# A change to a kernel

A Trainium2 kernel in raw Bass. Each change is traced through the code before it is run; then its result is given, and at the end why.

## The inputs

The reference program's inputs, by name, type and shape:

~~~text
x: float32 [16, 256, 256]
ctx_1024: float32 [16, 256, 256]
L0_attn_Wq: float32 [256, 256]
L0_attn_Wk: float32 [256, 256]
L0_attn_Wv: float32 [256, 256]
L0_attn_Wb: float32 [256, 16]
L0_attn_Wo: float32 [256, 256]
L0_attn_Wfd: float32 [256, 16]
L0_attn_bfd: float32 [16]
L0_attn_Wsd: float32 [256, 16]
L0_attn_bsd: float32 [16]
L0_attn_Wtf1: float32 [16, 8]
L0_attn_btf1: float32 [8]
L0_attn_Wtf2: float32 [8, 1]
L0_attn_btf2: float32 [1]
L0_xattn_wq: float32 [256, 256]
L0_xattn_wk: float32 [256, 256]
L0_xattn_wv: float32 [256, 256]
L0_xattn_wo_w: float32 [256, 256]
L0_xattn_wo_b: float32 [256]
L0_ffn_in_proj_w: float32 [4, 768, 256]
L0_ffn_in_proj_b: float32 [4, 768]
L0_ffn_out_proj_w: float32 [4, 256, 256]
L0_ffn_out_proj_b: float32 [4, 256]
L0_ffn_ln1_w: float32 [4, 256]
L0_ffn_ln1_b: float32 [4, 256]
L0_ffn_lin1_w: float32 [4, 1024, 256]
L0_ffn_lin1_b: float32 [4, 1024]
L0_ffn_lin2_w: float32 [4, 256, 1024]
L0_ffn_lin2_b: float32 [4, 256]
L0_ffn_ln2_w: float32 [4, 256]
L0_ffn_ln2_b: float32 [4, 256]
L0_ffn_gate_w: float32 [4, 256]
L0_ffn_gate_b: float32 [4]
L1_attn_W_qkv: float32 [256, 768]
L1_xattn_igate_kernel: float32 [768, 4]
L1_xattn_igate_bias: float32 [4]
L1_xattn_fgate_kernel: float32 [768, 4]
L1_xattn_fgate_bias: float32 [4]
L1_xattn_outnorm_scale: float32 [256]
L1_ffn_gate_w: float32 [32, 256]
L1_ffn_gate_bias: float32 [32]
L1_ffn_expert_gate: float32 [32, 128, 256]
L1_ffn_expert_up: float32 [32, 128, 256]
L1_ffn_expert_down: float32 [32, 256, 128]
L1_ffn_shared_gate: float32 [256, 256]
L1_ffn_shared_up: float32 [256, 256]
L1_ffn_shared_down: float32 [256, 256]
~~~

## The kernel

This version passes the check below. Parts that the changes do not touch are left out, as marked.

~~~python
from contextlib import ExitStack
import concourse.bass as bass
from concourse import mybir
F32 = mybir.dt.float32
BF16 = mybir.dt.bfloat16
U32 = mybir.dt.uint32
F32R = mybir.dt.float32r
ALU = mybir.AluOpType
ACT = mybir.ActivationFunctionType
AX = mybir.AxisListType
P = 128
BATCH, SEQ, DIM = 16, 256, 256
HEADS, HD = 16, 16
KT = DIM // P
PAIRS = BATCH // 2
TILES = 4
TOK = TILES * P
WINDOW = 64
EXPERTS0, DFF = 4, 1024
FB = DFF // P
EXPERTS1, INNER = 32, 128
ALL_EXPERTS = EXPERTS1 + 2
LN_EPS = 1e-5
MASKED = -1e30
FAR = -3e38
UNITS = 2 * HEADS
QUADS = UNITS // 4
PROBS = 6
BLOCKS = HEADS // 2
class Signal:
    def __init__(self, ctx, nc, name, per, base=0):
        self.sem = ctx.enter_context(nc.semaphore(name))
        self.per = per
        self.base = base
    def __call__(self, it, k):
        return self.sem, it * self.per + (self.base + k)
    def after(self, iterations, per=None):
        later = Signal.__new__(Signal)
        later.sem, later.per, later.base = self.sem, self.per if per is None else per, self.base + iterations * self.per
        return later
def build(nc, d, out):
    with ExitStack() as ctx:
        def sb(name, shape, dt=F32):
            return ctx.enter_context(nc.sbuf_tensor(name, shape, dt))
        def signal(name, per, base=0):
            return Signal(ctx, nc, name, per, base)
        PS = ctx.enter_context(nc.psum_tensor("PS", [P, 8, 512], F32))
        xs = {n: nc.dram_tensor(f"scratch_{n}", (32 * P, DIM), F32).ap() for n in ("x2", "x3", "x5")}
        xsT = {n: nc.dram_tensor(f"scratch_{n}T", (DIM, 32 * P), F32).ap() for n in ("x2", "x3", "x5")}
        route_dram = nc.dram_tensor("scratch_route", (32 * P, ALL_EXPERTS), F32).ap()
        identity = sb("identity", [P, P])
        identity16 = sb("identity16", [P, P], BF16)
        ones = sb("ones", [P, P])
        after = sb("after", [P, P])
# ... lines 55 to 65 left out
        cT = sb("cT", [P, KT, TOK])
        qT = sb("qT", [P, KT, TOK])
        kT = sb("kT", [P, KT, TOK])
        q_high, q_low, k_high, k_low = (sb(n, [P, KT, TOK], F32R) for n in ("q_high", "q_low", "k_high", "k_low"))
        stack_q = sb("stack_q", [P, 2, 4, P], F32R)
        stack_k = sb("stack_k", [P, 2, 4, P], F32R)
        pick_head = sb("pick_head", [P, HEADS, P], F32R)
        V1 = sb("V1", [P, TILES, HEADS, 32])
        prob = sb("prob", [P, PROBS, 2, SEQ])
        neg_max = sb("neg_max", [P, 2, HEADS])
        max_split = sb("max_split", [P, 2, P], F32R)
        maxT = sb("maxT", [P, 2, SEQ], F32R)
        inv_sum = sb("inv_sum", [P, 2, 2, HEADS])
        o = sb("o", [P, TILES, DIM])
# ... lines 80 to 92 left out
        dve_chain = ctx.enter_context(nc.semaphore("dve_chain"))
        pool_chain = ctx.enter_context(nc.semaphore("pool_chain"))
        links = {}
        def link(eng, chain, ins):
            links[eng] = links.get(eng, 0) + 1
            ins.then_inc(chain, 1)
            eng.wait_ge(chain, links[eng])
        def restart(eng, chain):
            eng.sem_clear(chain)
            links[eng] = 0
        def tokens(t):
            return slice(t * P, (t + 1) * P)
        def attention_signals():
            return {k: signal(f"att_{k}", n) for k, n in
                    (("input", 1), ("high", KT), ("low", KT), ("stacked", 2 * BLOCKS), ("q", BLOCKS), ("k", BLOCKS),
                     ("scores", UNITS), ("max", UNITS), ("maxsplit", 2), ("maxturned", 2), ("maxT", 2),
                     ("scoresT", UNITS), ("exp", UNITS), ("pv", QUADS), ("outT", 2), ("outturned", 2), ("normed", 2))}
        def stack_bank(n):
            return 2 + n % 6
        def pe_attention(pe, it, a, mask):
            def stack(g):
                if g % 4 == 0:
                    pe.wait_ge(*a["low"](it, g // 4 + 1))
                for n in (2 * g, 2 * g + 1):
                    if g >= 3:
                        pe.wait_ge(*a[("q", "k")[n % 2]](it, g - 2))
                    high, low, place = ((q_high, q_low, stack_q), (k_high, k_low, stack_k))[n % 2]
                    bank = stack_bank(n)
                    pe.matmul(PS[:, bank, :], place[:, 0, g % 4, :], high[:, g // 4, :], start=True, stop=False)
                    pe.matmul(PS[:, bank, :], place[:, 1, g % 4, :], low[:, g // 4, :], start=False, stop=True)\
                        .then_inc(a["stacked"].sem, 1)
            def scores(n):
                s, h = n // HEADS, n % HEADS
                g, r = h // 2, 64 * (h % 2)
                if n >= 2:
                    pe.wait_ge(*a["max"](it, n - 1))
                if mask is not None:
                    pe.matmul(PS[:, h % 2, :], identity16[:, :], mask[:, :, :], start=True, stop=False)
                for qt in range(2):
                    last = pe.matmul(PS[:, h % 2, qt * SEQ:(qt + 1) * SEQ],
                                     stacked_q[r:r + 64, g, s * SEQ + qt * P:s * SEQ + (qt + 1) * P],
                                     stacked_k[r:r + 64, g, s * SEQ:(s + 1) * SEQ], start=(mask is None),
                                     stop=(mask is None or qt == 1))
                last.then_inc(a["scores"].sem, 1)
            def scores_t(n):
                s, h = n // HEADS, n % HEADS
                g, r = h // 2, 64 * (h % 2)
                bank = 2 + h % 2
                if n >= 2:
                    pe.wait_ge(*a["exp"](it, n - 1))
                if mask is not None:
                    pe.matmul(PS[:, bank, :], identity16[:, :], mask[:, :, :], start=True, stop=False)
                pe.matmul(PS[:, bank, :].rearrange("p (k q) -> p k q", k=2), pick_head[r:r + 64, h, :],
                          maxT[r:r + 64, s, :].unsqueeze(1).to_broadcast([64, 2, SEQ]), start=(mask is None), stop=False)
                for kt in range(2):
                    last = pe.matmul(PS[:, bank, kt * SEQ:(kt + 1) * SEQ],
                                     stacked_k[r:r + 64, g, s * SEQ + kt * P:s * SEQ + (kt + 1) * P],
                                     stacked_q[r:r + 64, g, s * SEQ:(s + 1) * SEQ], start=False, stop=(kt == 1))
                last.then_inc(a["scoresT"].sem, 1)
            def values(quad):
                pe.wait_ge(*a["exp"](it, 4 * quad + 4))
                for kt in range(2):
                    for n in range(4 * quad, 4 * quad + 4):
                        s, h = n // HEADS, n % HEADS
                        last = pe.matmul(PS[32 * (h % 4):32 * (h % 4) + 32, 4 + 2 * s + h // 8,
                                            (h // 4 % 2) * SEQ:(h // 4 % 2 + 1) * SEQ],
                                         V1[:, 2 * s + kt, h, :], prob[:, n % PROBS, kt, :], start=(kt == 0), stop=(kt == 1))
                last.then_inc(a["pv"].sem, 1)
            def turn_max(s):
                pe.wait_ge(*a["maxsplit"](it, s + 1))
                for qt in range(2):
                    last = pe.transpose(PS[:, 4 + 2 * s, qt * P:(qt + 1) * P],
                                        max_split[:, qt, :].bitcast(F32), identity[:, :])
                last.then_inc(a["maxturned"].sem, 1)
            def turn_out(s):
                pe.wait_ge(*a["outT"](it, s + 1))
                for qt in range(2):
                    for g in range(4):
                        last = pe.transpose(PS[:, 4 + 2 * s + qt, g * P:(g + 1) * P],
                                            outT[:, g, qt * P:(qt + 1) * P], identity[:, :])
                last.then_inc(a["outturned"].sem, 1)
            for g in range(BLOCKS + 2):
                if g < BLOCKS:
                    stack(g)
                if g >= 2:
                    pe.wait_ge(*a["k"](it, g - 1))
                    scores(2 * g - 4)
                    scores(2 * g - 3)
            turn_max(0)
            scores(HEADS)
            scores(HEADS + 1)
            pe.wait_ge(*a["maxT"](it, 1))
            for i in range(0, HEADS, 2):
                if i > 0:
                    scores(HEADS + i)
                scores_t(i)
                if i > 0:
                    scores(HEADS + i + 1)
                scores_t(i + 1)
                if i % 4 == 0 and i > 0:
                    values(i // 4 - 1)
            turn_max(1)
            values(QUADS // 2 - 1)
            pe.wait_ge(*a["maxT"](it, 2))
            for i in range(0, HEADS, 2):
                scores_t(HEADS + i)
                scores_t(HEADS + i + 1)
                if i % 4 == 0 and i > 0:
                    values(QUADS // 2 + i // 4 - 1)
                if i == 10:
                    turn_out(0)
            values(QUADS - 1)
            turn_out(1)
        def act_attention(act, it, a):
            act.wait_ge(*a["input"](it, 1))
            for ki in range(KT):
                act.activation(q_high[:, ki, :], qT[:, ki, :], ACT.Copy)
                act.activation(k_high[:, ki, :], kT[:, ki, :], ACT.Copy).then_inc(a["high"].sem, 1)
            for n in range(2 * BLOCKS):
                act.wait_ge(*a["stacked"](it, n + 1))
                dst, done = ((stacked_q, "q"), (stacked_k, "k"))[n % 2]
                act.activation(dst[:, n // 2, :], PS[:, stack_bank(n), :], ACT.Copy).then_inc(a[done].sem, 1)
            for n in range(UNITS):
                act.wait_ge(*a["scoresT"](it, n + 1))
                if n >= PROBS:
                    act.wait_ge(*a["pv"](it, (n - PROBS) // 4 + 1))
                act.activation(prob[:, n % PROBS, :, :].rearrange("p k q -> p (k q)"), PS[:, 2 + n % 2, :], ACT.Exp)\
                    .then_inc(a["exp"].sem, 1)
                if n == HEADS + 6:
                    act.wait_ge(*a["pv"](it, QUADS // 2))
                    act.activation(oT[:, :, :], PS[:, 4:6, :], ACT.Copy)\
                        .then_inc(a["outT"].sem, 1)
            act.wait_ge(*a["pv"](it, QUADS))
            act.wait_ge(*a["outturned"](it, 1))
            act.activation(oT[:, :, :], PS[:, 6:8, :], ACT.Copy)\
                .then_inc(a["outT"].sem, 1)
        def dve_attention(dve, it, a):
            for ki in range(KT):
                dve.wait_ge(*a["high"](it, ki + 1))
                dve.tensor_tensor(q_low[:, ki, :], qT[:, ki, :], q_high[:, ki, :].bitcast(F32), ALU.subtract)
                dve.tensor_tensor(k_low[:, ki, :], kT[:, ki, :], k_high[:, ki, :].bitcast(F32), ALU.subtract)\
                    .then_inc(a["low"].sem, 1)
            for n in range(UNITS):
                s, h = n // HEADS, n % HEADS
                dve.wait_ge(*a["scores"](it, n + 1))
                dve.tensor_reduce(neg_max[:, :, h], PS[:, h % 2, :].rearrange("p (q k) -> p q k", q=2),
                                  AX.X, ALU.max, negate=True).then_inc(a["max"].sem, 1)
                if h == HEADS - 1:
                    dve.wait_ge(*a["max"](it, n + 1))
                    split = max_split[:, :, :].rearrange("p q (w r) -> p q w r", w=2)
                    twice = neg_max[:, :, :].unsqueeze(2).to_broadcast([P, 2, 2, HEADS])
                    link(dve, dve_chain, dve.tensor_copy(split[:, :, :, 0:HEADS], twice))
                    dve.tensor_tensor(split[:, :, :, HEADS:32], twice, split[:, :, :, 0:HEADS].bitcast(F32), ALU.subtract)\
                        .then_inc(a["maxsplit"].sem, 1)
                    dve.wait_ge(*a["maxturned"](it, s + 1))
                    dve.tensor_copy(maxT[:, s, :], PS[:, 4 + 2 * s, 0:SEQ]).then_inc(a["maxT"].sem, 1)
            for s in range(2):
                dve.wait_ge(*a["outturned"](it, s + 1))
                heads = PS[:, 4 + 2 * s:6 + 2 * s, :].rearrange("p q (h e) -> p q h e", e=32)
                link(dve, dve_chain, dve.reciprocal(inv_sum[:, s, :, :], heads[:, :, :, HD]))
                dve.tensor_tensor(o[:, 2 * s:2 * s + 2, :].rearrange("p q (h e) -> p q h e", e=HD), heads[:, :, :, 0:HD],
                                  inv_sum[:, s, :, :].unsqueeze(3).to_broadcast([P, 2, HEADS, HD]), ALU.mult)\
                    .then_inc(a["normed"].sem, 1)
        def pe_turn(pe, src, bank, tiles=TILES):
            for t in range(tiles):
                for ki in range(KT):
                    last = pe.transpose(PS[:, bank + t // 2, ((t % 2) * 2 + ki) * P:((t % 2) * 2 + ki + 1) * P],
                                        src[:, t, ki * P:(ki + 1) * P], identity[:, :])
            return last
        def act_turned(act, dst, bank, tiles=TILES):
            for b in range(tiles // 2):
                last = act.activation(
                    dst[:, :, 2 * b * P:(2 * b + 2) * P].rearrange("p k (t j) -> p t k j", t=2),
                    PS[:, bank + b, :].rearrange("p (t k j) -> p t k j", t=2, k=2), ACT.Copy)
            return last
        def dve_stats(dve, src, ready, tiles=TILES):
            for t in range(tiles):
                ins = dve.bn_stats(stats[:, t, :], src[:, t, :])
            link(dve, dve_chain, ins)
            for t in range(tiles):
                ins = dve.bn_aggr(mv[:, t, :], stats[:, t, :])
            link(dve, dve_chain, ins)
            dve.tensor_scalar(var_eps[:, 0:tiles], mv[:, 0:tiles, 1], LN_EPS, None, ALU.add).then_inc(ready.sem, 1)
        def dve_normalise(dve, dst, src, tiles=TILES):
            for t in range(tiles):
                ins = dve.tensor_scalar(dst[:, t, :], src[:, t, :], mv[:, t, 0:1], rstd[:, t:t + 1],
                                        ALU.subtract, ALU.mult)
            return ins
        def pool_rstd(pool, it, var_ready, rstd_ready, k=1, tiles=TILES):
            pool.wait_ge(*var_ready(it, k))
            pool.tensor_tensor(rstd[:, 0:tiles], var_eps[:, 0:tiles], minus_half[:, 0:tiles], ALU.pow).then_inc(rstd_ready.sem, 1)
        attention_buffers, phase1_buffers, phase2_buffers = ExitStack(), ExitStack(), ExitStack()
        stacked_q, stacked_k = (attention_buffers.enter_context(nc.sbuf_tensor(n, [P, BLOCKS, TOK], F32R))
                                for n in ("stacked_q", "stacked_k"))
        attention_buffers.close()
        STACKED = 2 * BLOCKS * TOK
        sb1 = lambda name, shape, dt=F32: phase1_buffers.enter_context(nc.sbuf_tensor(name, shape, dt))
        big = sb1("big", [P, TILES, 512])
        kw = big[:, :, :].rearrange("p t (f d) -> p t f d", f=2)
        qk = sb1("qk", [P, TILES, 512])
# ... lines 293 to 345 left out
        mask_stage = [big[:, n, :].rearrange("p (t k) -> p t k", t=2) for n in range(2)]
        stack_stage = [qkT[:, 2 * n:2 * n + 2, :].rearrange("p n (g r) -> p n g r", g=4) for n in range(2)]
        X1_WEIGHTS = [(wqk, "wqk"), (wvg, "wvg"), (wo, "wo"), (xwq, "xwq"), (xwk, "xwk"), (xwv, "xwv"), (xwo, "xwo"),
                      (wtf1, "wtf1"), (wtf2, "wtf2"), (gate0, "gate0"), (gate0_bias, "gate0_bias"),
                      (decay_bias, "decay_bias"), (btf1, "btf1"), (btf2, "btf2"), (wo_b, "wo_b"),
                      (cosT, "cosT"), (sinT, "sinT"), (stack_stage[0], "stack_q"), (stack_stage[1], "stack_k"),
                      (qk, "pick_head"),
                      (block_diag, "block_diag"), (identity, "identity"),
                      (after, "after"), (upto, "upto"), (mask_stage[0], "window_mask"), (mask_stage[1], "causal_mask")]
        WEIGHTS1 = 16 * len(X1_WEIGHTS)
        def rows(ap, it, n):
            return ap[bass.ds(it * (n * P), n * P), :].rearrange("(t p) f -> p t f", p=P)
        def columns(ap, it, n):
            return ap[:, bass.ds(it * n * P, n * P)].rearrange("(k p) t -> p k t", p=P)
        def sp_load1(sp, it):
            sp.dma_start(xT[:, :, :], columns(d["xT"], it, TILES)).then_inc(in1.sem, 16)
            sp.dma_start(cT[:, :, :], columns(d["ctxT"], it, TILES)).then_inc(in1.sem, 16)
            sp.dma_start(x[:, :, :], rows(d["x"], it, TILES)).then_inc(in1.sem, 16)
        def sp_store1(sp, it):
            sp.wait_ge(*one["x2"](it, 1))
            sp.dma_start(rows(xs["x2"], it, TILES), y[:, :, :]).then_inc(stored1.sem, 16)
            sp.wait_ge(*one["x2T"](it, 1))
            sp.dma_start(columns(xsT["x2"], it, TILES), yT[:, :, :]).then_inc(stored1.sem, 16)
        def sp_phase1(sp):
            sp.sem_inc(stored1.sem, 32)
            for dst, name in X1_WEIGHTS:
                sp.dma_start(dst[tuple(slice(None) for _ in dst.shape)], d[name]).then_inc(weights_loaded.sem, 16)
            sp_load1(sp, 0)
            with sp.Fori(0, PAIRS - 1) as it:
                sp.wait_ge(*one["x1"](it, 1))
                sp.wait_ge(*one["kv"](it, 1))
                sp_load1(sp, it + 1)
                sp_store1(sp, it)
            sp_store1(sp, PAIRS - 1)
            sp.wait_ge(*stored1(PAIRS - 1, 32))
# ... lines 381 to 535 left out
        def dve_phase1(dve):
            dve.wait_ge(weights_loaded.sem, WEIGHTS1)
            link(dve, dve_chain, dve.memset(V1[:, :, :, :], 0.0))
            dve.memset(V1[:, :, :, HD:HD + 1], 1.0)
            for n, dst in enumerate((stack_q, stack_k)):
                dve.tensor_copy(dst[:, :, :, :], stack_stage[n])
            dve.tensor_copy(pick_head[:, :, :].rearrange("p h k -> p (h k)"),
                            qk[:, :, :].rearrange("p t f -> p (t f)"))
            dve.memset(max_split[:, :, :].bitcast(F32), 0.0)
            dve.memset(logits8[:, :, :], FAR)
            dve.tensor_scalar(nbtf1[:, :], btf1[:, :], -1.0, None, ALU.mult)
            link(dve, dve_chain, dve.tensor_scalar(nbtf2[:, :], btf2[:, :], -1.0, None, ALU.mult))
            dve.memset(eps6[:, :], 1e-6)
            dve.tensor_copy(window_mask[:, :, :], mask_stage[0])
            dve.tensor_copy(causal_mask[:, :, :], mask_stage[1])
            dve.tensor_copy(identity16[:, :], identity[:, :])
            dve.memset(mean_col[:, :], 1.0 / SEQ)
            dve.memset(minus_half[:, :], -0.5)
            dve.memset(ones[:, :], 1.0).then_inc(consts_ready.sem, 1)
            dve.wait_ge(*consts_ready(0, 1))
            with dve.Fori(0, PAIRS) as it:
                restart(dve, dve_chain)
                heads = lambda ap: ap.rearrange("p t (h e) -> p t h e", e=HD)
                spread = lambda ap: ap.unsqueeze(3).to_broadcast([P, TILES, HEADS, HD])
                dve.wait_ge(*one["qkvg"](it, 1))
                dve.tensor_tensor(gate_sb[:, :, :], PS[:, 4:8, DIM:DIM + 48],
                                  decay_bias[:, :].unsqueeze(1).to_broadcast([P, TILES, 48]),
                                  ALU.add).then_inc(one["gz"].sem, 1)
                dve.wait_ge(*one["sq"](it, 1))
                link(dve, dve_chain, dve.tensor_reduce(sumsq[:, :], big[:, :, :].rearrange("p t (h e) -> p (t h) e", e=HD),
                                                       AX.X, ALU.add))
                dve.tensor_scalar(sumsq[:, :], sumsq[:, :], 1e-24, None, ALU.max).then_inc(one["sumsq"].sem, 1)
                dve.wait_ge(*one["gexp"](it, 1))
                link(dve, dve_chain, dve.tensor_scalar(gate_exp[:, :, :], gate_exp[:, :, :], 1.0, None, ALU.add))
# ... lines 570 to 573 left out
                link(dve, dve_chain, dve.tensor_tensor(
                    qk[:, :, :].rearrange("p t (h e) -> p (t h) e", e=HD),
                    PS[:, 0:4, :].rearrange("p t (h e) -> p (t h) e", e=HD),
                    inv_norm[:, :].unsqueeze(2).to_broadcast([P, P, HD]), ALU.mult))
# ... lines 578 to 620 left out
                def rope(pa, pb, scale, dst):
                    for sign, first, second, blk in ((ALU.subtract, cosT, sinT, 0), (ALU.add, sinT, cosT, 1)):
                        dve.scalar_tensor_tensor(out=rope_a[:, :], in0=pa, scalar=scale, in1=first[:, :],
                                                 op0=ALU.mult, op1=ALU.mult)
                        link(dve, dve_chain, dve.scalar_tensor_tensor(out=rope_b[:, :], in0=pb, scalar=scale,
                                                                      in1=second[:, :], op0=ALU.mult, op1=ALU.mult))
                        link(dve, dve_chain, dve.tensor_tensor(dst[:, blk, :], rope_a[:, :], rope_b[:, :], sign))
# ... lines 628 to 669 left out
        def pool_phase1(pool):
            pool.wait_ge(weights_loaded.sem, WEIGHTS1)
            pool.wait_ge(*consts_ready(0, 1))
            with pool.Fori(0, PAIRS) as it:
                pool.wait_ge(*one["sumsq"](it, 1))
                pool.tensor_tensor(inv_norm[:, :], sumsq[:, :], minus_half[:, :], ALU.pow).then_inc(one["rnorm"].sem, 1)
                pool_rstd(pool, it, one["var"], one["rstd"])
                pool.wait_ge(*one["x1"](it, 1))
                pool.tensor_tensor(xb[:, :, :], xn[:, :, :], wo_b[:, :].unsqueeze(1).to_broadcast([P, TILES, DIM]),
                                   ALU.add).then_inc(one["x1b"].sem, 1)
                pool_rstd(pool, it, one["var"], one["rstd"], 2)
        phase1_buffers.close()
        ctx.enter_context(phase2_buffers)
        sb2 = lambda name, shape, dt=F32: phase2_buffers.enter_context(nc.sbuf_tensor(name, shape, dt))
        hT = sb2("hT", [P, 2, FB, SEQ])
        sb2("under_stacked2", [P, STACKED - 2 * FB * SEQ])
        W_QKV, W_OUT, W_UP, W_DOWN = 2 * 768 + DIM + 4, 2 * DIM + 3 * DIM, KT * DFF + FB, FB * DIM + 3 * DIM
# ... lines 687 to 700 left out
        PIECES = (("qkv", w_qkv, "f_qkv"), ("out", w_out, "f_out"), ("up", w_up, "f_up"), ("down", w_down, "f_down"))
        def sp_piece(sp, it, expert, n):
            name, dst, src = PIECES[n]
            for e in range(2):
                sp.dma_start(dst[:, e, :], d[src][bass.ds(expert[e], 1), :, :].rearrange("a p n -> p (a n)"))\
                    .then_inc(loaded2[name].sem, 16)
        def sp_experts(sp, it):
            return [sp.value_load(expert_index[0:1, bass.ds(it * 2 + e, 1)], min_val=0, max_val=EXPERTS0 - 1)
                    for e in range(2)]
        def sp_store2(sp, it):
            sp.wait_ge(*two["x3"](it, 1))
            sp.dma_start(rows(xs["x3"], it, 2), y[:, 0:2, :]).then_inc(stored2.sem, 16)
            sp.wait_ge(*two["x3T"](it, 1))
            sp.dma_start(columns(xsT["x3"], it, 2), yT[:, :, 0:SEQ]).then_inc(stored2.sem, 16)
# ... lines 715 to 825 left out
                def scale_shift(w, start):
                    for e in range(2):
                        last = dve.tensor_tensor(halves(xn, e), halves(xn, e), row(w, e, start), ALU.mult)
                    link(dve, dve_chain, last)
                    for e in range(2):
                        last = dve.tensor_tensor(halves(xn, e), halves(xn, e), row(w, e, start + DIM), ALU.add)
                    return last
# ... lines 833 to 890 left out
        sb3 = lambda name, shape, dt=F32: phase3_buffers.enter_context(nc.sbuf_tensor(name, shape, dt))
        NH, DH = 4, 64
        SLOT_HEADS = (0, 2, 1, 3)
        GROUPS = 4
# ... lines 895 to 917 left out
        CT = sb3("CT", [P, 2, NH, SEQ])
# ... lines 919 to 946 left out
        def sp_load3(sp, it):
            sp.dma_start(xT[:, :, :], columns(xsT["x3"], it, TILES)).then_inc(in3.sem, 16)
            sp.dma_start(x[:, :, :], rows(xs["x3"], it, TILES)).then_inc(in3.sem, 16)
            sp.dma_start(cT[:, :, :], columns(d["ctxT"], it, TILES)).then_inc(in3.sem, 16)
            sp.dma_start(c[:, :, :], rows(d["ctx"], it, TILES)).then_inc(in3.sem, 16)
        def sp_store3(sp, it):
            sp.wait_ge(*three["x5"](it, 1))
            sp.dma_start(rows(xs["x5"], it, TILES), y[:, :, :]).then_inc(stored3.sem, 16)
            sp.wait_ge(*three["x5T"](it, 1))
            sp.dma_start(columns(xsT["x5"], it, TILES), yT[:, :, :]).then_inc(stored3.sem, 16)
            sp.wait_ge(*three["route"](it, 1))
            sp.dma_start(rows(route_dram, it, TILES), route[:, :, :]).then_inc(stored3.sem, 16)
        def sp_phase3(sp):
            for dst, name in W3:
                sp.dma_start(dst[tuple(slice(None) for _ in dst.shape)], d[name]).then_inc(weights_loaded.sem, 16)
            sp_load3(sp, 0)
            with sp.Fori(0, PAIRS - 1) as it:
                sp.wait_ge(*three["h"](it, 4))
                sp_load3(sp, it + 1)
                sp_store3(sp, it)
            sp_store3(sp, PAIRS - 1)
            sp.wait_ge(*stored3(PAIRS - 1, 48))
        def width(t):
            return (t % 2 + 1) * P
        def pe_phase3(pe):
            pe.wait_ge(weights_loaded.sem, WEIGHTS1 + 16 * len(W3))
            with pe.Fori(0, PAIRS) as it:
# ... lines 974 to 984 left out
                for t in range(TILES):
                    s, w = t // 2, width(t)
                    pe.matmul(PS[:, t, 0:w], identity16[:, :], causal_mask[:, t % 2, 0:w], start=True, stop=False)
                    for ki in range(KT):
                        last = pe.matmul(PS[:, t, 0:w], qT[:, ki, tokens(t)], kT[:, ki, s * SEQ:s * SEQ + w],
                                         start=False, stop=(ki == 1))
                    last.then_inc(three["scores"].sem, 1)
                pe.wait_ge(*three["v"](it, 1))
                for s in range(2):
# ... lines 994 to 1071 left out
        def act_phase3(act):
            with act.Fori(0, PAIRS) as it:
# ... lines 1074 to 1076 left out
                for t in range(TILES):
                    act.wait_ge(*three["max"](it, t + 1))
                    act.activation(aprob[:, t, 0:width(t)], PS[:, t, 0:width(t)], ACT.Exp, bias=neg_max3[:, t:t + 1],
                                   accum_out=row_sum[:, t:t + 1]).then_inc(three["exp"].sem, 1)
# ... lines 1081 to 1091 left out
                def mix_exp(t):
                    act.wait_ge(*three["run"](it, t + 1))
                    if t >= 2:
                        act.wait_ge(*three["C"](it, t - 1))
                    for slot, h in enumerate(SLOT_HEADS):
                        src = PS[:, 4 * (t % 2) + slot // 2, (slot % 2) * SEQ:(slot % 2) * SEQ + width(t)]
                        last = act.activation(Dm[:, t % 2, slot, 0:width(t)], src, ACT.Exp, bias=neg_run[:, t, h:h + 1])
                    last.then_inc(three["D"].sem, 1)
# ... lines 1100 to 1118 left out
        def dve_phase3(dve):
# ... lines 1120 to 1124 left out
            with dve.Fori(0, PAIRS) as it:
                restart(dve, dve_chain)
                def chained(ins):
                    link(dve, dve_chain, ins)
# ... lines 1129 to 1131 left out
                for t in range(TILES):
                    dve.wait_ge(*three["scores"](it, t + 1))
                    dve.tensor_reduce(neg_max3[:, t:t + 1], PS[:, t, 0:width(t)], AX.X, ALU.max, negate=True)\
                        .then_inc(three["max"].sem, 1)
                dve.wait_ge(*three["exp"](it, 4))
                chained(dve.reciprocal(row_sum[:, :], row_sum[:, :]))
# ... lines 1138 to 1150 left out
                dve.scalar_tensor_tensor(out=abs_f[:, :, :], in0=forget, scalar=-1.0, in1=forget,
                                         op0=ALU.mult, op1=ALU.max).then_inc(three["abs"].sem, 1)
                chained(dve.tensor_scalar(min_f[:, :, :], forget, 0.0, None, ALU.min))
                dve.wait_ge(*three["flog"](it, 1))
# ... lines 1155 to 1161 left out
                def mix_max(t):
                    dve.wait_ge(*three["ab"](it, t + 1))
                    base = 4 * (t % 2)
                    src = PS[:, base:base + 2, :].rearrange("p b (h k) -> p b h k", h=2)[:, :, :, 0:width(t)]
                    dve.tensor_reduce(by_slot(neg_run[:, t, :]), src, AX.X, ALU.max, negate=True).then_inc(three["run"].sem, 1)
                def mix_c(t):
                    dve.wait_ge(*three["D"](it, t + 1))
                    if t >= 2:
                        dve.wait_ge(*three["Cturned"](it, t - 1))
                    base = 4 * (t % 2) + 2
                    src = PS[:, base:base + 2, :].rearrange("p b (h k) -> p (b h) k", h=2)[:, :, 0:width(t)]
                    dst = Cm[:, t % 2, :, 0:width(t)]
                    dve.scalar_tensor_tensor(out=dst, in0=src, scalar=float(DH) ** -0.5, in1=Dm[:, t % 2, :, 0:width(t)],
                                             op0=ALU.mult, op1=ALU.mult).then_inc(three["C"].sem, 1)
                    dve.wait_ge(*three["C"](it, t + 1))
                    chained(dve.tensor_reduce(by_slot(row_C[:, t, :]), dst.rearrange("p (b h) k -> p b h k", b=2),
                                              AX.X, ALU.add))
# ... lines 1179 to 1200 left out
                chained(dve.tensor_scalar(hmean[:, :], hmean[:, :], 1.0 / DH, None, ALU.mult))
                dve.tensor_tensor(per_head, per_head, spread(hmean[:, :]), ALU.subtract).then_inc(three["hc"].sem, 1)
                dve.wait_ge(*three["hsq"](it, 1))
                chained(dve.tensor_reduce(hvar[:, :], hsq[:, :, :].rearrange("p t (h e) -> p (t h) e", h=NH), AX.X, ALU.add))
# ... lines 1205 to 1253 left out
        def pool_phase3(pool):
            with pool.Fori(0, PAIRS) as it:
                pool_rstd(pool, it, three["var"], three["rstd"], 1)
                pool.wait_ge(*three["hvar"](it, 1))
                pool.tensor_tensor(hvar[:, :], hvar[:, :], minus_half[:, 0:TILES * NH], ALU.pow)\
                    .then_inc(three["hrstd"].sem, 1)
                pool_rstd(pool, it, three["var"], three["rstd"], 2)
        phase3_buffers.close()
        sb4 = lambda name, shape, dt=F32: ctx.enter_context(nc.sbuf_tensor(name, shape, dt))
        NT = BATCH * SEQ // P
        NG = NT // TILES
        W_EXPERT = 2 * KT * INNER + DIM
# ... lines 1266 to 1273 left out
        STEPS = 2 * NG
# ... lines 1275 to 1300 left out
                def up(n):
                    j, g = n // NG, n % NG
                    if g == 0:
                        pe.wait_ge(*expert_loaded[j](it, 16))
                    pe.wait_ge(*four["hidden"](it, n - 1))
                    for m in range(2):
                        for ki in range(KT):
                            col = (ki * 2 + m) * INNER
                            last = pe.matmul(PS[:, 2 * (n % 2) + m, :], w_expert[:, j, col:col + INNER],
                                             xT4[:, ki, g * TOK:(g + 1) * TOK], start=(ki == 0), stop=(ki == 1))
                    last.then_inc(four["gu"].sem, 1)
                def down(n):
                    j = n // NG
                    pe.wait_ge(*four["hidden"](it, n + 1))
                    pe.wait_ge(*four["added"](it, n - 1))
                    for t in range(TILES):
                        last = pe.matmul(PS[:, 4 + 2 * (n % 2) + t // 2, (t % 2) * DIM:(t % 2 + 1) * DIM],
                                         hT4[:, n % 2, tokens(t)], w_expert[:, j, 2 * KT * INNER:],
                                         start=True, stop=True)
                    last.then_inc(four["down"].sem, 1)
# ... lines 1321 to 1325 left out
        def act_phase4(act):
            with act.Fori(0, ALL_EXPERTS // 2) as it:
                for n in range(STEPS):
                    act.wait_ge(*four["gu"](it, n + 1))
                    act.wait_ge(*four["hidden"](it, n - 1))
                    act.activation(silu_g[:, n % 2, :], PS[:, 2 * (n % 2), :], ACT.Silu).then_inc(four["silu"].sem, 1)
# ... lines 1332 to 1336 left out
                def hidden(n):
                    dve.wait_ge(*four["silu"](it, n + 1))
                    if n >= 2:
                        dve.wait_ge(*four["down"](it, n - 1))
                    dve.tensor_tensor(hT4[:, n % 2, :], silu_g[:, n % 2, :], PS[:, 2 * (n % 2) + 1, :], ALU.mult)\
                        .then_inc(four["hidden"].sem, 1)
                def add(n):
                    j, g = n // NG, n % NG
                    dve.wait_ge(*four["down"](it, n + 1))
                    for t in range(TILES):
                        tile = TILES * g + t
                        last = dve.scalar_tensor_tensor(
                            out=acc[:, tile, :], in0=PS[:, 4 + 2 * (n % 2) + t // 2, (t % 2) * DIM:(t % 2 + 1) * DIM],
                            scalar=route4[:, tile, bass.ds(it * 2 + j, 1)], in1=acc[:, tile, :],
                            op0=ALU.mult, op1=ALU.add)
                    last.then_inc(four["added"].sem, 1)
# ... lines 1353 to 1366 left out
        def pool_phase4(pool):
            with pool.Fori(0, NG) as g:
                pool_rstd(pool, g, four_ln["var"], four_ln["rstd"])
        block = ctx.enter_context(nc.Block())
        @block.sync
        def _(sp):
            sp_phase1(sp)
            sp_phase2(sp)
            sp_phase3(sp)
            sp_phase4(sp)
        @block.tensor
        def _(pe):
            pe_phase1(pe)
            pe_phase2(pe)
            pe_phase3(pe)
            pe_phase4(pe)
        @block.scalar
        def _(act):
            act_phase1(act)
            act_phase2(act)
            act_phase3(act)
            act_phase4(act)
        @block.vector
        def _(dve):
            dve_phase1(dve)
            dve_phase2(dve)
            dve_phase3(dve)
            dve_phase4(dve)
        @block.gpsimd
        def _(pool):
            pool_phase1(pool)
            pool_phase2(pool)
            pool_phase3(pool)
            pool_phase4(pool)
def more_layout(f, h, np):
    E = "L0_ffn_"
# ... lines 1403 to 1416 left out
    M = "L1_xattn_"
# ... lines 1418 to 1422 left out
    F = "L1_ffn_"
# ... lines 1424 to 1426 left out
    both = np.concatenate([gate.transpose(0, 2, 1).reshape(-1, KT, 128, INNER),
                           up1.transpose(0, 2, 1).reshape(-1, KT, 128, INNER)], 3)
    both = both.transpose(0, 2, 1, 3).reshape(-1, 128, KT * 2 * INNER)
    h["experts"] = np.concatenate([both, down1.transpose(0, 2, 1)], 2)
def _rows(w, rows=128):
    import numpy as np
    return np.ascontiguousarray(w.reshape(w.shape[0] // rows, rows, w.shape[1]).transpose(1, 0, 2))
def _spread(v):
    import numpy as np
    return np.ascontiguousarray(np.broadcast_to(np.asarray(v).reshape(1, -1), (128, np.asarray(v).size)))
def _column(v):
    import numpy as np
    return np.ascontiguousarray(np.asarray(v).reshape(-1, 128).T)
def layout(a):
    import numpy as np
    f = {k: np.asarray(v) for k, v in a.items()}
    P = 128
# ... lines 1444 to 1448 left out
    L = "L0_attn_"
    h["wqk"] = _rows(np.concatenate([f[L + "Wq"], f[L + "Wk"]], 1))
    h["wvg"] = _rows(np.concatenate([f[L + "Wv"], f[L + "Wb"], f[L + "Wfd"], f[L + "Wsd"]], 1))
    h["decay_bias"] = _spread(np.concatenate([np.zeros(16, np.float32), f[L + "bfd"], f[L + "bsd"]]))
    h["wo"] = _rows(f[L + "Wo"])
    w1 = np.zeros((P, KT, P), np.float32)
    w2 = np.zeros((P, HEADS), np.float32)
    for n in range(HEADS):
        w1[16 * (n % 8):16 * (n % 8) + 16, n // 8, 8 * n:8 * n + 8] = f[L + "Wtf1"]
        w2[8 * n:8 * n + 8, n:n + 1] = f[L + "Wtf2"]
    h["wtf1"], h["wtf2"] = w1, w2
    h["btf1"] = np.ascontiguousarray(np.tile(f[L + "btf1"], HEADS).reshape(P, 1))
    h["btf2"] = _spread(f[L + "btf2"])
    X = "L0_xattn_"
# ... lines 1463 to 1465 left out
    h["gate0"] = _rows(f["L0_ffn_gate_w"].T)
    h["gate0_bias"] = f["L0_ffn_gate_b"].reshape(1, -1)
    half = DIM // 2
    inv_freq = (1.0 / np.float32(10000.0) ** (np.arange(half, dtype=np.float32) / half)).astype(np.float32)
    angle = (np.arange(SEQ, dtype=np.float32)[:, None] * inv_freq[None, :]).astype(np.float32).T
    h["cosT"] = np.ascontiguousarray(np.tile(np.cos(angle), (1, 2)).astype(np.float32))
    h["sinT"] = np.ascontiguousarray(np.tile(np.sin(angle), (1, 2)).astype(np.float32))
    row = np.arange(P)
    for name, halves in (("stack_q", (0, 1, 0)), ("stack_k", (0, 0, 1))):
        place = np.zeros((P, 2, 4, P), np.float32)
        for g in range(4):
            for j in range(2):
                for n, part in enumerate(halves):
                    for e in range(HD):
                        place[32 * g + HD * j + e, part, g, 64 * j + HD * n + e] = 1.0
        h[name] = place
    pick = np.zeros((P, HEADS, P), np.float32)
    for n in range(HEADS):
        pick[64 * (n % 2) + n, n] = pick[64 * (n % 2) + HEADS + n, n] = 1.0
    h["pick_head"] = pick.reshape(P, TILES, 2 * DIM)
    h["block_diag"] = (row[:, None] // HD == row[None, :] // HD).astype(np.float32)
    heads = np.zeros((4, 4, P), np.float32)
    for n in range(4):
        heads[n, n, :] = 1.0
    h["head_rows"] = heads
    h["identity"] = np.eye(P, dtype=np.float32)
    h["after"] = (row[:, None] > row[None, :]).astype(np.float32)
    h["upto"] = (row[:, None] <= row[None, :]).astype(np.float32)
    q = (np.arange(2)[:, None] * P + row[None, :])[:, :, None]
    k = np.arange(SEQ)[None, None, :]
    window = np.where(np.abs(k - q) <= WINDOW, 0.0, MASKED)
    causal = np.where(k <= q, 0.0, MASKED)
    for n, m in (("window_mask", window), ("causal_mask", causal)):
        h[n] = np.ascontiguousarray(m.transpose(1, 0, 2).astype(np.float32))
    more_layout(f, h, np)
    return h
def kernel(**inputs):
    import numpy as np
# ... lines 1504 to 1506 left out
    arrays = {n: np.ascontiguousarray(v) for n, v in layout(inputs).items()}
    nc = bacc.Bacc("TRN2", target_bir_lowering=False, num_devices=1)
    d = {n: nc.dram_tensor(f"in_{n}", v.shape, mb.dt.from_np(v.dtype), kind="ExternalInput").ap()
         for n, v in arrays.items()}
    out = nc.dram_tensor("out", (BATCH * SEQ, DIM), F32, kind="ExternalOutput").ap()
    build(nc, d, out)
    r = run_bass_kernel_spmd(nc, [{f"in_{n}": v for n, v in arrays.items()}], core_ids=[0])
    return r.results[0]["out"].reshape(BATCH, SEQ, DIM)
~~~

## The check

Each version is built for the chip and then run in the instruction-level simulator with its race detector on. The run must end, and the outputs must be finite and agree with the reference within bounds. A version can fail by a data race, a semaphore race, a deadlock, NaN or inf, wrong values, a read of memory that it has not written, or a refusal by the build. The simulator fills memory that was never written with NaN and refuses most reads of bytes that still belong to an earlier tile.

## Change 1, to the kernel above

~~~diff
--- before.py
+++ after.py
@@ -25,6 +25,9 @@
 FAR = -3e38
 UNITS = 2 * HEADS
 QUADS = UNITS // 4
+BATCH_UNITS = 8
+BATCHES = UNITS // BATCH_UNITS
+LAG = 12
 PROBS = 6
 BLOCKS = HEADS // 2
 class Signal:
@@ -69,7 +72,7 @@
         q_high, q_low, k_high, k_low = (sb(n, [P, KT, TOK], F32R) for n in ("q_high", "q_low", "k_high", "k_low"))
         stack_q = sb("stack_q", [P, 2, 4, P], F32R)
         stack_k = sb("stack_k", [P, 2, 4, P], F32R)
-        pick_head = sb("pick_head", [P, HEADS, P], F32R)
+        pick_head = sb("pick_head", [P, BATCH_UNITS, P], F32R)
         V1 = sb("V1", [P, TILES, HEADS, 32])
         prob = sb("prob", [P, PROBS, 2, SEQ])
         neg_max = sb("neg_max", [P, 2, HEADS])
@@ -105,7 +108,7 @@
         def attention_signals():
             return {k: signal(f"att_{k}", n) for k, n in
                     (("input", 1), ("high", KT), ("low", KT), ("stacked", 2 * BLOCKS), ("q", BLOCKS), ("k", BLOCKS),
-                     ("scores", UNITS), ("max", UNITS), ("maxsplit", 2), ("maxturned", 2), ("maxT", 2),
+                     ("scores", UNITS), ("max", UNITS), ("maxsplit", BATCHES), ("maxturned", BATCHES), ("maxT", BATCHES),
                      ("scoresT", UNITS), ("exp", UNITS), ("pv", QUADS), ("outT", 2), ("outturned", 2), ("normed", 2))}
         def stack_bank(n):
             return 2 + n % 6
@@ -137,13 +140,13 @@
             def scores_t(n):
                 s, h = n // HEADS, n % HEADS
                 g, r = h // 2, 64 * (h % 2)
-                bank = 2 + h % 2
+                bank, slot = 2 + h % 2, n // BATCH_UNITS % 2
                 if n >= 2:
                     pe.wait_ge(*a["exp"](it, n - 1))
                 if mask is not None:
                     pe.matmul(PS[:, bank, :], identity16[:, :], mask[:, :, :], start=True, stop=False)
-                pe.matmul(PS[:, bank, :].rearrange("p (k q) -> p k q", k=2), pick_head[r:r + 64, h, :],
-                          maxT[r:r + 64, s, :].unsqueeze(1).to_broadcast([64, 2, SEQ]), start=(mask is None), stop=False)
+                pe.matmul(PS[:, bank, :].rearrange("p (k q) -> p k q", k=2), pick_head[r:r + 64, n % BATCH_UNITS, :],
+                          maxT[r:r + 64, slot, :].unsqueeze(1).to_broadcast([64, 2, SEQ]), start=(mask is None), stop=False)
                 for kt in range(2):
                     last = pe.matmul(PS[:, bank, kt * SEQ:(kt + 1) * SEQ],
                                      stacked_k[r:r + 64, g, s * SEQ + kt * P:s * SEQ + (kt + 1) * P],
@@ -158,11 +161,10 @@
                                             (h // 4 % 2) * SEQ:(h // 4 % 2 + 1) * SEQ],
                                          V1[:, 2 * s + kt, h, :], prob[:, n % PROBS, kt, :], start=(kt == 0), stop=(kt == 1))
                 last.then_inc(a["pv"].sem, 1)
-            def turn_max(s):
-                pe.wait_ge(*a["maxsplit"](it, s + 1))
+            def turn_max(b):
+                pe.wait_ge(*a["maxsplit"](it, b + 1))
                 for qt in range(2):
-                    last = pe.transpose(PS[:, 4 + 2 * s, qt * P:(qt + 1) * P],
-                                        max_split[:, qt, :].bitcast(F32), identity[:, :])
+                    last = pe.transpose(PS[:, 7, qt * P:(qt + 1) * P], max_split[:, qt, :].bitcast(F32), identity[:, :])
                 last.then_inc(a["maxturned"].sem, 1)
             def turn_out(s):
                 pe.wait_ge(*a["outT"](it, s + 1))
@@ -171,36 +173,26 @@
                         last = pe.transpose(PS[:, 4 + 2 * s + qt, g * P:(g + 1) * P],
                                             outT[:, g, qt * P:(qt + 1) * P], identity[:, :])
                 last.then_inc(a["outturned"].sem, 1)
-            for g in range(BLOCKS + 2):
-                if g < BLOCKS:
-                    stack(g)
-                if g >= 2:
-                    pe.wait_ge(*a["k"](it, g - 1))
-                    scores(2 * g - 4)
-                    scores(2 * g - 3)
-            turn_max(0)
-            scores(HEADS)
-            scores(HEADS + 1)
-            pe.wait_ge(*a["maxT"](it, 1))
-            for i in range(0, HEADS, 2):
-                if i > 0:
-                    scores(HEADS + i)
-                scores_t(i)
-                if i > 0:
-                    scores(HEADS + i + 1)
-                scores_t(i + 1)
-                if i % 4 == 0 and i > 0:
-                    values(i // 4 - 1)
-            turn_max(1)
-            values(QUADS // 2 - 1)
-            pe.wait_ge(*a["maxT"](it, 2))
-            for i in range(0, HEADS, 2):
-                scores_t(HEADS + i)
-                scores_t(HEADS + i + 1)
-                if i % 4 == 0 and i > 0:
-                    values(QUADS // 2 + i // 4 - 1)
-                if i == 10:
-                    turn_out(0)
+            stack(0)
+            stack(1)
+            for n in range(UNITS + LAG):
+                if n % 2 == 0 and n // 2 + 2 < BLOCKS:
+                    stack(n // 2 + 2)
+                if n % 2 == 0 and n // 2 < BLOCKS:
+                    pe.wait_ge(*a["k"](it, n // 2 + 1))
+                if n < UNITS:
+                    scores(n)
+                if n % BATCH_UNITS == 1 and n > 1:
+                    turn_max(n // BATCH_UNITS - 1)
+                t = n - LAG
+                if t >= 0:
+                    if t % BATCH_UNITS == 0:
+                        pe.wait_ge(*a["maxT"](it, t // BATCH_UNITS + 1))
+                    scores_t(t)
+                    if t >= 5 and t % 4 == 1:
+                        values(t // 4 - 1)
+                    if t == HEADS + 6:
+                        turn_out(0)
             values(QUADS - 1)
             turn_out(1)
         def act_attention(act, it, a):
@@ -232,20 +224,28 @@
                 dve.tensor_tensor(q_low[:, ki, :], qT[:, ki, :], q_high[:, ki, :].bitcast(F32), ALU.subtract)
                 dve.tensor_tensor(k_low[:, ki, :], kT[:, ki, :], k_high[:, ki, :].bitcast(F32), ALU.subtract)\
                     .then_inc(a["low"].sem, 1)
+            def copy_max(b):
+                dve.wait_ge(*a["maxturned"](it, b + 1))
+                if b >= 2:
+                    dve.wait_ge(*a["scoresT"](it, (b - 1) * BATCH_UNITS))
+                dve.tensor_copy(maxT[:, b % 2, :], PS[:, 7, 0:SEQ]).then_inc(a["maxT"].sem, 1)
             for n in range(UNITS):
-                s, h = n // HEADS, n % HEADS
+                h = n % HEADS
                 dve.wait_ge(*a["scores"](it, n + 1))
                 dve.tensor_reduce(neg_max[:, :, h], PS[:, h % 2, :].rearrange("p (q k) -> p q k", q=2),
                                   AX.X, ALU.max, negate=True).then_inc(a["max"].sem, 1)
-                if h == HEADS - 1:
+                b = n // BATCH_UNITS
+                if n % BATCH_UNITS == BATCH_UNITS - 1:
                     dve.wait_ge(*a["max"](it, n + 1))
                     split = max_split[:, :, :].rearrange("p q (w r) -> p q w r", w=2)
-                    twice = neg_max[:, :, :].unsqueeze(2).to_broadcast([P, 2, 2, HEADS])
-                    link(dve, dve_chain, dve.tensor_copy(split[:, :, :, 0:HEADS], twice))
-                    dve.tensor_tensor(split[:, :, :, HEADS:32], twice, split[:, :, :, 0:HEADS].bitcast(F32), ALU.subtract)\
+                    twice = neg_max[:, :, h + 1 - BATCH_UNITS:h + 1].unsqueeze(2).to_broadcast([P, 2, 2, BATCH_UNITS])
+                    high = split[:, :, :, 0:BATCH_UNITS]
+                    link(dve, dve_chain, dve.tensor_copy(high, twice))
+                    dve.tensor_tensor(split[:, :, :, BATCH_UNITS:2 * BATCH_UNITS], twice, high.bitcast(F32), ALU.subtract)\
                         .then_inc(a["maxsplit"].sem, 1)
-                    dve.wait_ge(*a["maxturned"](it, s + 1))
-                    dve.tensor_copy(maxT[:, s, :], PS[:, 4 + 2 * s, 0:SEQ]).then_inc(a["maxT"].sem, 1)
+                if n % BATCH_UNITS == 1 and b > 0:
+                    copy_max(b - 1)
+            copy_max(BATCHES - 1)
             for s in range(2):
                 dve.wait_ge(*a["outturned"](it, s + 1))
                 heads = PS[:, 4 + 2 * s:6 + 2 * s, :].rearrange("p q (h e) -> p q h e", e=32)
@@ -349,7 +349,7 @@
                       (wtf1, "wtf1"), (wtf2, "wtf2"), (gate0, "gate0"), (gate0_bias, "gate0_bias"),
                       (decay_bias, "decay_bias"), (btf1, "btf1"), (btf2, "btf2"), (wo_b, "wo_b"),
                       (cosT, "cosT"), (sinT, "sinT"), (stack_stage[0], "stack_q"), (stack_stage[1], "stack_k"),
-                      (qk, "pick_head"),
+                      (qk[:, 0:2, :], "pick_head"),
                       (block_diag, "block_diag"), (identity, "identity"),
                       (after, "after"), (upto, "upto"), (mask_stage[0], "window_mask"), (mask_stage[1], "causal_mask")]
         WEIGHTS1 = 16 * len(X1_WEIGHTS)
@@ -540,7 +540,7 @@
             for n, dst in enumerate((stack_q, stack_k)):
                 dve.tensor_copy(dst[:, :, :, :], stack_stage[n])
             dve.tensor_copy(pick_head[:, :, :].rearrange("p h k -> p (h k)"),
-                            qk[:, :, :].rearrange("p t f -> p (t f)"))
+                            qk[:, 0:2, :].rearrange("p t f -> p (t f)"))
             dve.memset(max_split[:, :, :].bitcast(F32), 0.0)
             dve.memset(logits8[:, :, :], FAR)
             dve.tensor_scalar(nbtf1[:, :], btf1[:, :], -1.0, None, ALU.mult)
@@ -1479,10 +1479,10 @@
                     for e in range(HD):
                         place[32 * g + HD * j + e, part, g, 64 * j + HD * n + e] = 1.0
         h[name] = place
-    pick = np.zeros((P, HEADS, P), np.float32)
-    for n in range(HEADS):
-        pick[64 * (n % 2) + n, n] = pick[64 * (n % 2) + HEADS + n, n] = 1.0
-    h["pick_head"] = pick.reshape(P, TILES, 2 * DIM)
+    pick = np.zeros((P, BATCH_UNITS, P), np.float32)
+    for n in range(BATCH_UNITS):
+        pick[64 * (n % 2) + n, n] = pick[64 * (n % 2) + BATCH_UNITS + n, n] = 1.0
+    h["pick_head"] = pick.reshape(P, 2, 2 * DIM)
     h["block_diag"] = (row[:, None] // HD == row[None, :] // HD).astype(np.float32)
     heads = np.zeros((4, 4, P), np.float32)
     for n in range(4):
~~~

### Trace

1. Hunks in order.
   - Constants: `BATCH_UNITS = 8`, `BATCHES = 4`, `LAG = 12`.
   - `pick_head` shrinks to [128, 8, 128].
   - Signals `maxsplit`, `maxturned`, `maxT`: `per` goes from 2 to 4.
   - `scores_t`: adds `slot = n // 8 % 2`, with the pick index `n % 8`.
   - `turn_max(b)`: always writes bank 7, columns 0..255.
   - PE order: one loop `for n in range(UNITS + LAG)` over stack, scores, `turn_max`, `scores_t`, values and `turn_out(0)`.
   - DVE: the split is done per batch of 8, and `copy_max(b)` copies bank 7 into `maxT[:, b % 2, :]`.
   - Loading: `pick_head` is staged through `qk[:, 0:2, :]`.
   - Host: `pick` has 8 entries, reshaped to [128, 2, 512].

2. Do shapes and staging agree? `pick_head` has 8·128 = 1024 elements per partition, and `qk[:, 0:2, :]` has 2·512 = 1024. The host array is (128, 2, 512). The DMA loop slices `dst` by its three dims, the same three as the host array. The copy reads exactly the loaded elements after `dve.wait_ge(weights_loaded.sem, WEIGHTS1)`, and the list length is unchanged. This closes.

3. Do the split layout and `pick` agree? `max_split` viewed as [p, q, 2, 64] gets the high parts at columns 0..7 and the low parts at 8..15 of each half. The remaining columns are zeroed by the memset in `dve_phase1`. After the transpose, unit n is at rows 64·w + n % 8 and 64·w + 8 + n % 8.
   - `pick` sets rows `64 * (n % 2) + n` and `+ BATCH_UNITS`. `scores_t` uses r = 64·(h % 2), and n % 8 has the parity of h, so the right half is selected.
   - The slice `neg_max[:, :, h + 1 - 8:h + 1]` is heads 0..7 at h = 7 and 8..15 at h = 15.
   - The values therefore agree.

4. Are `max_split` and `maxT` reused safely? Batch b+1 writes `max_split` on DVE at unit 8b+15. `copy_max(b)` has already run at unit 8b+9, behind `maxturned` b+1, so the transpose has read it. `copy_max(2)` overwrites slot 0 after `scoresT` reaches 8, so units 0..7 have read it. `copy_max(3)` waits for 16. For progress, `scoresT` 8 is produced at PE trip n = 19 and `copy_max(2)` is needed for t = 16 at n = 28, so no cycle arises there.

5. Who uses bank 7 before the first `turn_max`? `stack_bank(n)` is 2 + n % 6, so stack indices 5 and 11 use bank 7. The schedule of stacks is:
   - before the loop: stacks 0 and 1, indices 0..3, banks 2..5;
   - n = 0: stack 2, indices 4 and 5, banks 6 and 7;
   - n = 2: stack 3, banks 2 and 3;
   - n = 4: stack 4, banks 4 and 5;
   - n = 6: stack 5, indices 10 and 11, banks 6 and 7;
   - n = 8: stack 6, indices 12 and 13, banks 2 and 3;
   - n = 10: stack 7, banks 4 and 5.

   Index 11 is read out of bank 7 by ACT with `act.activation(dst[:, n // 2, :], PS[:, stack_bank(n), :], ACT.Copy)`, which raises `k` to 6 within the iteration.

6. Does anything make PE wait for that copy before `turn_max(0)`? `turn_max(0)` is issued at n = 9. The PE waits on `k` up to then are `n // 2 + 1` at n = 0, 2, 4, 6, 8, that is 1 to 5. Stack 6 at n = 8 waits only for `q` and `k` at 4. The value 6 is first demanded at n = 10, one trip later.
   - `turn_max(0)` itself waits for `maxsplit` 1. DVE raises that after reducing units 0..7, which depend on `scores` up to 8 and on blocks 0..3.
   - DVE waits on ACT only through `high`, which precedes all the stack copies. No path from ACT's index 11 read reaches PE by n = 9.
   - The transpose writes `PS[:, 7, 0:256]`, the bytes ACT reads as columns 0..255 of that copy. This is an unordered read and write of one PSUM bank. The Trainium skill's PSUM page says different engines on the same bank and quadrant are not arbitrated and must be guarded by semaphores by bank. The order is left to speed alone.

7. Are the other banks covered? `scores_t(0)` at n = 12 writes bank 2 after `k` 7, which follows index 12 in ACT's strict FIFO order. `scores_t(1)` writes bank 3 after the same wait covers index 13. `values(0)` runs at t = 5, n = 17, after `k` 8 was awaited at n = 14, covering indices 14 and 15 in banks 4 and 5. Quad 6 first writes bank 7 at t = 29, n = 41, after `maxT` 4 was awaited at t = 24. These close.

8. How often is `turn_max` called? The condition is `n % BATCH_UNITS == 1 and n > 1` and n runs 0..43. It holds at n = 9, 17, 25, 33 and 41, giving b = 0, 1, 2, 3 and 4. Five calls stand against `BATCHES` = 4.
   - `turn_max(4)` at n = 41 waits for `maxsplit` at 4·it + 5. In iteration 0 that is 5, while DVE raises it at units 7, 15, 23 and 31 only, to 4.
   - Could DVE reach the next iteration and supply the fifth? After `copy_max(3)` it waits for `outturned` 2, which needs `turn_out(1)`, issued after the PE loop. PE stands at n = 41, so neither moves. This is a certain deadlock if the run gets there.

9. Do the ACT waits hold until then? `exp` n = 6 needs `pv` 1, from `values(0)` at t = 5. n = 10 needs `pv` 2, from t = 9. The copy after n = 22 needs `pv` 4, from `values(3)` at t = 17. `turn_out(0)` at t = 22 follows `scores_t(22)` in the same trip, so ACT can reach its copy. Nothing stops the run earlier than n = 41 by waiting.

10. Two faults stand. The unordered pair on bank 7 belongs to every schedule, because no wait links it, and it is met at n = 9 of the first attention iteration. The deadlock is certain too, but lies at n = 41 of the same loop. A detector that follows semaphore order should stop the run first at the bank 7 transpose against ACT's copy of stack index 11. If it judged only by accesses overlapping in time, ACT would probably be done and the hang would show instead. The forecast is a data race, with the deadlock as the close alternative.

Verdict before the run: it fails with a data race (chance of passing: 2 in 100).

### Result

The version failed with a data race.

~~~text
PsumBankConflict: PSUM bank conflict (core 0): PE WRITE(PS) and the earlier Activation READ(PS) both use PSUM bank 7, partitions 0-31, and nothing orders them: the earlier instruction is Activation instruction #29 and engine PE is only synchronized with Activation instructions through #27.
Prior Instruction I-2356 : ACT Activation wait:S[att_stacked]>=R[Activation_tmp_2353] out=[dt.float32r@stacked_k_set+2560:[[4096, 128], [1, 512]]] in=[dt.float32@PS_set+3584:[[4096, 128], [1, 512]], 0, 1, 0] func=ActivationFunctionType.Copy  update:S[att_k]++1
Current Instruction I-696 :  PE Matmult wait:S[att_maxsplit]>=R[PE_tmp_693] out=[dt.float32@PS_set+3584:[[4096, 128], [1, 128]]] in=[dt.float32@identity_set:[[128, 128], [1, 128]], dt.float32@max_split_set:[[256, 128], [1, 128]]] start_tensor_calc=True stop_tensor_calc=True is_transpose=True tile_size=(128, 128) tile_position=(0, 0) 
~~~

## Trying a fix

Step 6 found it: `turn_max(0)` writes bank 7 (PS+3584) while Activation #29 reads index 11 (stacked_k+2560, block 5); PE is ordered only through #27, index 9. PE must await `k` 6 first. Step 8's fifth `turn_max` call is cut too.

~~~diff
--- before.py
+++ after.py
@@ -163,4 +163,5 @@
                 last.then_inc(a["pv"].sem, 1)
             def turn_max(b):
+                pe.wait_ge(*a["k"](it, BLOCKS - 2))
                 pe.wait_ge(*a["maxsplit"](it, b + 1))
                 for qt in range(2):
@@ -183,5 +184,5 @@
                 if n < UNITS:
                     scores(n)
-                if n % BATCH_UNITS == 1 and n > 1:
+                if n % BATCH_UNITS == 1 and 1 < n < UNITS + 2:
                     turn_max(n // BATCH_UNITS - 1)
                 t = n - LAG
~~~

`BLOCKS - 2` is 6, the count ACT raises after index 11, and stack 5 was issued at n = 6, so the wait adds no cycle. The trip limit leaves calls at n = 9, 17, 25 and 33, matching `BATCHES`. Later bank 7 writers follow `maxT` 4. The remaining risk is a further fault in left-out lines, such as phase 2's use of the attention, which this race hid; that seems small. Chance of passing: 88 in 100.

The patched version passed the check.

The run confirms that both edits together pass; neither was tested alone, and the patched version was not run on a chip. The `k` wait cures the conflict. Only `turn_max(0)` needs it: later calls already follow `k` 8, awaited at n = 14. That later bank 7 writers follow `maxT` 4 holds of quads 6 and 7 and of `turn_out(1)`; `turn_max(1)` to `turn_max(3)` come before `maxT` 4, and `maxsplit` orders each after the preceding `copy_max`.

## Why change 1 failed

The deciding rule is the message's: accesses by two engines to one bank in the same 32 partitions must be ordered, and nothing ordered these two. In the earlier kernel `turn_max(0)` followed the wait for `k` 8 and wrote bank 4. The Trainium skill's PSUM page says the hardware raises `PSUM_COLLISION`, so on a chip the two accesses collide if they overlap in time; whether they would was not run.

The trace in hindsight. Step 6 decided it, and the result settles step 10's doubt on order: the checker stopped at the unordered pair, before n = 41. Step 8's second fault recounts correctly, but no run reached it; the patched version lacks it, since `1 < n < UNITS + 2` leaves n = 9, 17, 25 and 33. No deciding step rested on left-out lines.

To carry over. When a transpose or other PE write moves to another PSUM bank or to another place in a loop, find the other engines' accesses to that bank in the same 32-partition quadrants, before and after the write, and check that waits, direct or through another engine, order each against it at that trip; in a loop with a drain tail, count the calls against the signal's total.
